# A change to a kernel

A Trainium2 kernel in Tile for eight cores. Each change is traced through the code before it is run; then its result is given, and at the end why.

## The inputs

From the reference program:

~~~python
kernel_name = 'mk_prb_d1_jaxref_r8_1775c2'
~~~

The reference program's inputs, by name, type and shape, before any split over the cores:

~~~text
L0_attn_hidden_states: bfloat16 [8, 256, 128]
L0_attn_Wq: bfloat16 [128, 128]
L0_attn_Wf: bfloat16 [128, 128]
L0_attn_Wi: bfloat16 [128, 128]
L0_attn_g_weight: bfloat16 [128]
L0_attn_Wo: bfloat16 [128, 128]
L0_ffn_centroids: bfloat16 [8, 128]
L0_ffn_Wp: bfloat16 [128, 128]
L0_ffn_bp: bfloat16 [128]
L0_ffn_W1: bfloat16 [8, 128, 512]
L0_ffn_b1: bfloat16 [8, 512]
L0_ffn_W2: bfloat16 [8, 512, 128]
L0_ffn_b2: bfloat16 [8, 128]
~~~

## The kernel

This version passes the check below.

~~~python
import math
import concourse.bass as bass
import concourse.tile as tile
from concourse import mybir
from concourse.libnrt import (
    PhysicalAddress,
    get_dma_mask_from_physical,
    logical_to_physical_core_id,
)
F32 = mybir.dt.float32
F16 = mybir.dt.float16
BF16 = mybir.dt.bfloat16
U32 = mybir.dt.uint32
ALU = mybir.AluOpType
ACT = mybir.ActivationFunctionType
ENG = mybir.EngineType
H = 8
DK = 16
D = 128
T = 256
E = 8
F = 512
PE_BIAS = (0, 1, 3)
NP = 8
def input_shard_spec():
    return {"L0_attn_hidden_states": (("core_a", "core_b", "hbm"), None, None)}
def kernel(tc: tile.TileContext, ins: dict, outs: list) -> None:
    nc = tc.nc
    out = outs[0]
    x_d = ins["L0_attn_hidden_states"]
    V, S, P, PE, SP = nc.vector, nc.scalar, nc.gpsimd, nc.tensor, nc.sync
    with (
        tc.sbuf_pool(name="const", bufs=1) as cp,
        tc.sbuf_pool(name="work", bufs=1) as wp,
        tc.tile_pool(name="dram", bufs=1, space=bass.MemoryType.DRAM) as drp,
        tc.psum_pool(name="ph", bufs=2) as php,
        tc.psum_pool(name="py", bufs=2) as pyp,
        tc.psum_pool(name="pd", bufs=2) as pdp,
        tc.psum_pool(name="pr", bufs=1) as prp,
        tc.psum_pool(name="po", bufs=1) as pop,
        tc.manual_schedule(engines={ENG.PE, ENG.Activation, ENG.DVE, ENG.Pool, ENG.SP}),
    ):
        x = cp.tile([128, 2, D], BF16, name="x")
        wf = cp.tile([D, D], BF16, name="wf")
        wq = cp.tile([D, D], BF16, name="wq")
        wi = cp.tile([D, D], BF16, name="wi")
        wo = cp.tile([D, D], BF16, name="wo")
        wpj = cp.tile([D, D], BF16, name="wpj")
        gw = cp.tile([D, 1], BF16, name="gw")
        bp = cp.tile([D, 1], BF16, name="bp")
        cen = cp.tile([128, D], BF16, name="cen")
        b1r = cp.tile([128, F], BF16, name="b1r")
        b2 = cp.tile([128, 2, D], BF16, name="b2")
        w1 = cp.tile([D, E, F], BF16, name="w1")
        w2 = cp.tile([128, E, 4, D], BF16, name="w2")
        land = cp.tile([128, 8, 2 * D], BF16, name="land")
        onesf = cp.tile([128, 128], F32, name="onesf")
        onesb = cp.tile([128, 1], BF16, name="onesb")
        identf = cp.tile([128, 128], F32, name="identf")
        identb = cp.tile([128, 128], BF16, name="identb")
        iden16 = cp.tile([128, 128], F16, name="iden16")
        bo = cp.tile([128, H], BF16, name="bo")
        pwn = cp.tile([128, 2], F32, name="pwn")
        pwh = cp.tile([128, 4], F32, name="pwh")
        epst = cp.tile([128, 1], F32, name="epst")
        iot = cp.tile([128, E], U32, name="iot")
        xT = cp.tile([D, T + 1], F16, name="xT")
        dx = cp.tile([D, T], F16, name="dx")
        wie = cp.tile([D, NP, H, DK], BF16, name="wie")
        dum = cp.tile([128, 512], BF16, name="dum")
        scr = cp.tile([128, 2], F32, name="scr")
        combp = wp.tile([128, 128], F32, name="combp")
        w1v = ins["L0_ffn_W1"].rearrange("e d f -> d e f")
        w2v = ins["L0_ffn_W2"].rearrange("e (p j) d -> p e j d", j=4)
        SP.dma_start(out=x[:], in_=x_d[0].rearrange("(p i) d -> p i d", i=2))
        V.memset(cen[:].bitcast(U32), 0)
        S.dma_start(out=cen[0:E, :], in_=ins["L0_ffn_centroids"][:, :])
        SP.dma_start(out=wi[:], in_=ins["L0_attn_Wi"][:, :])
        S.dma_start(out=wf[:], in_=ins["L0_attn_Wf"][:, :])
        V.memset(dum[:].bitcast(U32), 0)
        V.memset(epst[:], 1e-5)
        V.memset(xT[:, 0:1], 0.0)
        V.memset(land[:].bitcast(F32), 0.0)
        V.memset(onesb[:], 1.0)
        V.memset(b1r[:].bitcast(U32), 0)
        SP.dma_start(out=wpj[:], in_=ins["L0_ffn_Wp"][:, :])
        SP.dma_start(out=wq[:], in_=ins["L0_attn_Wq"][:, :])
        SP.dma_start(out=bp[:], in_=ins["L0_ffn_bp"][:].rearrange("(p o) -> p o", o=1))
        SP.dma_start(out=b1r[0:E, :], in_=ins["L0_ffn_b1"][:, :])
        SP.dma_start(out=w1[:, 0:1], in_=w1v[:, 0:1])
        SP.dma_start(out=w2[:, 0:1], in_=w2v[:, 0:1])
        SP.dma_start(out=w1[:, 1:3], in_=w1v[:, 1:3])
        SP.dma_start(out=w1[:, 3:5], in_=w1v[:, 3:5])
        SP.dma_start(out=w2[:, 1:5], in_=w2v[:, 1:5])
        P.memset(onesf[:], 1.0)
        P.affine_select(out=identf[:], in_=onesf[:], pattern=[[-1, 128]], compare_op=ALU.is_equal,
                        fill=0.0, base=0, channel_multiplier=1)
        P.tensor_copy(iden16[:], identf[:])
        P.tensor_copy(identb[:], identf[:])
        P.memset(pwn[:], -0.5)
        P.memset(pwh[:], 0.5)
        P.memset(bo[:], 0.125)
        P.affine_select(out=bo[:], in_=bo[:], pattern=[[-DK, H]], compare_op=ALU.is_ge,
                        fill=0.0, base=0, channel_multiplier=1)
        P.affine_select(out=bo[:], in_=bo[:], pattern=[[DK, H]], compare_op=ALU.is_ge,
                        fill=0.0, base=DK - 1, channel_multiplier=-1)
        P.iota(iot[:], pattern=[[1, E]], base=0, channel_multiplier=0)
        P.memset(b2[:].bitcast(U32), 0)
        qv = cp.tile([128, 2, D + 4], BF16, name="qv")
        left = 1e-5 * D
        for k in range(4):
            m, ex = math.frexp(left**0.5)
            c = math.floor(m * 256) / 256 * 2.0**ex if k < 3 else 0.0
            P.memset(qv[:, :, D + k : D + k + 1], c)
            left -= c * c
        P.memset(combp[:], 0.0)
        warm = php.tile([128, 512], F32, name="warm", tag="h")
        for n in [512] * 6 + [128] * 4:
            PE.matmul(warm[:, 0:n], lhsT=dum[:, 0:128], rhs=dum[:, 0:n], start=True, stop=True)
        cj = wp.tile([128, D], F16, name="cj")
        cs = wp.tile([128, 1], F32, name="cs")
        cm_ = wp.tile([128, 1], F32, name="cm_")
        ci = wp.tile([128, 1], F32, name="ci")
        csq = wp.tile([128, D], BF16, name="csq")
        wiv = wi[:].rearrange("d (h j) -> d j h", j=DK)
        def widen(c, eng):
            dst = wie[:, 4 * c : 4 * c + 4]
            src = wiv[:, 4 * c : 4 * c + 4].unsqueeze(3).to_broadcast([D, 4, H, DK])
            eng.tensor_copy(dst, src)
        st = wp.tile([128, 2, 6], F32, name="st")
        mv = wp.tile([128, 2, 2], F32, name="mv")
        for i in range(2):
            V.bn_stats(out=st[:, i], in_=x[:, i])
        for i in range(2):
            V.bn_aggr(out=mv[:, i], in_=st[:, i])
        V.scalar_tensor_tensor(csq[:], in0=cen[:], scalar=1.0, in1=cen[:], op0=ALU.mult, op1=ALU.mult, accum_out=cs[:])
        xc = wp.tile([128, 2, D], F16, name="xc")
        dg = wp.tile([128, 2, 128], F16, name="dg")
        rstd = wp.tile([128, 2], F32, name="rstd")
        for i in range(2):
            V.tensor_scalar(xc[:, i], x[:, i], mv[:, i, 0:1], None, op0=ALU.subtract)
        S.activation(rstd[:], mv[:, :, 1], ACT.Abs_reciprocal_sqrt, bias=epst[:])
        S.activation(scr[:, 1:2], epst[:], ACT.Gelu)
        widen(0, P)
        P.tensor_scalar(cm_[:], cs[:], 1e-14, None, op0=ALU.max)
        P.tensor_tensor(ci[:], cm_[:], pwn[:, 0:1], op=ALU.pow)
        P.tensor_scalar(ci[:], ci[:], 0.95, 1.0, op0=ALU.mult, op1=ALU.min)
        P.tensor_scalar(cj[:], cen[:], ci[:], None, op0=ALU.mult)
        widen(1, P)
        for i in range(2):
            V.tensor_scalar(dg[:, i], iden16[:], rstd[:, i : i + 1], None, op0=ALU.mult)
        xtp = [pop.tile([D, 128], F32, name="xtp0", tag="o"), pyp.tile([D, 128], F32, name="xtp1", tag="y")]
        for i in range(2):
            PE.matmul(xtp[i][:], lhsT=xc[:, i], rhs=dg[:, i], start=True, stop=True)
        rps = prp.tile([128, 5, 16], F32, name="rps", tag="r")
        PE.matmul(rps[:, 2, 0:8], lhsT=cs[:].to_broadcast([128, 128]), rhs=identf[:, 0:8], start=True, stop=True)
        xTt = xT[:, 1 : T + 1]
        xTi = [xT[:, 1 + i : T + 1 : 2] for i in range(2)]
        V.tensor_copy(xT[:, 1 : T + 1 : 2], xtp[0][:])
        V.tensor_copy(xT[:, 2 : T + 1 : 2], xtp[1][:])
        fps = pdp.tile([128, T], F32, name="fps", tag="d")
        for i in range(2):
            PE.matmul(fps[:, i::2], lhsT=wf[:], rhs=xTi[i], start=True, stop=True)
        V.tensor_tensor(dx[:], xT[:, 0:T], xTt, op=ALU.subtract)
        xp = pyp.tile([D, T], F32, name="xp", tag="y")
        PE.matmul(xp[:], lhsT=wpj[:], rhs=xTt, start=True, stop=True)
        dall = pop.tile([128, T], F32, name="dall", tag="o")
        tf = wp.tile([128, T], F32, name="tf")
        a = wp.tile([128, T], F32, name="a")
        tq = wp.tile([128, T], F32, name="tq")
        q = wp.tile([128, T], BF16, name="q")
        bpf = wp.tile([D, 1], F32, name="bpf")
        xps = wp.tile([D, T], F16, name="xps")
        xpq = wp.tile([D, T], BF16, name="xpq")
        dtiles = {}
        def dpair(j2):
            dps = pdp.tile([128, 2, T], F32, name="dps", tag="d")
            for jj in range(2):
                PE.matmul(dps[:, jj], lhsT=wie[:, 2 * j2 + jj].rearrange("d h k -> d (h k)"), rhs=dx[:],
                          start=True, stop=True)
            dtiles[j2] = dps
        us = wp.tile([128, DK, T], BF16, name="us")
        qus = wp.tile([128, DK, T], BF16, name="qus")
        dsb = wp.tile([128, T], F16, name="dsb")
        dram = drp.tile([128, T], F16, name="ddram")
        dd = wp.tile([128, DK - NP, T], F16, name="dd")
        def scan(j):
            src = dtiles[j // 2][:, j % 2] if j < NP else dd[:, j - NP]
            V.tensor_tensor_scan(us[:, j], src, a[:], 0.0, op0=ALU.add, op1=ALU.mult)
        def qmul(j, eng, n=1):
            if n == 1:
                eng.tensor_tensor(qus[:, j], us[:, j], q[:], op=ALU.mult)
            else:
                eng.tensor_tensor(qus[:, j : j + n], us[:, j : j + n],
                                  q[:].unsqueeze(1).to_broadcast([128, n, T]), op=ALU.mult)
        hps_of = {}
        hs = wp.tile([128, 2 * E, 2, T], BF16, name="hs")
        def mm1(n):
            e, h2 = divmod(n, 2)
            hps = php.tile([128, 2, T], F32, name="hps", tag="h")
            for k in range(2):
                j = 2 * h2 + k
                PE.matmul(hps[:, k], lhsT=w1[:, e, j::4], rhs=xTt, start=True, stop=n not in PE_BIAS)
                if n in PE_BIAS:
                    PE.matmul(hps[:, k], lhsT=b1r[:, j::4], rhs=identb[:, e : e + 1].to_broadcast([128, T]),
                              start=False, stop=True)
            hps_of[n] = hps
        def gelu(n):
            e, h2 = divmod(n, 2)
            if n in PE_BIAS:
                S.activation(hs[:, n], hps_of[n][:], ACT.Gelu)
                return
            for k in range(2):
                S.activation(hs[:, n, k], hps_of[n][:, k], ACT.Gelu,
                             bias=b1f[:, e, 2 * h2 + k : 2 * h2 + k + 1])
        yps = {}
        def mm2(n):
            e, h2 = divmod(n, 2)
            g = e // 2
            if n % 4 == 0:
                yps[g] = pyp.tile([128, 2, 2, D], F32, name="yps", tag="y")
            if n == 14:
                yps[4] = php.tile([128, 1, 2, D], F32, name="ylast", tag="h")
            dst = yps[4][:, 0] if e == 7 else yps[g][:, e % 2]
            first, last = (n % 2 == 0, n % 2 == 1) if e >= 6 else (n % 4 == 0, n % 4 == 3)
            for i in range(2):
                for k in range(2):
                    PE.matmul(dst[:, i], lhsT=hs[:, n, k, i::2], rhs=w2[:, e, 2 * h2 + k],
                              start=(first and i == 0 and k == 0),
                              stop=(last and i == 1 and k == 1), skip_group_check=True)
        otok = {}
        def open_otok(i, pool, tag):
            otok[i] = pool.tile([128, D + 4], F32, name="otok", tag=tag)
            PE.matmul(otok[i][:], lhsT=identb[:], rhs=qv[:, min(i, 1)], start=True, stop=False, skip_group_check=True)
        def red(j, ii=(0, 1, 2)):
            for i in ii:
                PE.matmul(otok[i][:, j:D:DK], lhsT=qus[:, j, min(i, 1) :: 2], rhs=bo[:], start=False,
                          stop=(j == DK - 1), skip_group_check=True)
        yc = wp.tile([128, E // 2, 2, 2, D], BF16, name="yc")
        def combine(u, eng, n=2):
            e = u // 2
            src = (yps[4][:] if e == 7 else yps[e // 2][:]).rearrange("p e i d -> p (e i) d")
            src = src[:, (u - 14 if e == 7 else u % 4) :][:, 0:n]
            dst = yc[:].rearrange("p g e i d -> p (g e i) d")[:, u : u + n]
            if eng is S:
                for k in range(n):
                    S.activation(dst[:, k], src[:, k], ACT.Copy, scale=combp[:, u + k : u + k + 1])
            else:
                eng.tensor_tensor(dst, src, combp[:, u : u + n].unsqueeze(2).to_broadcast([128, n, D]), op=ALU.mult)
        def gather(e):
            PE.matmul(rest_ps[:], lhsT=identb[:], rhs=yc[:, e // 2, e % 2].rearrange("p i d -> p (i d)"),
                      start=False, stop=(e == 6), skip_group_check=True)
        rt = wp.tile([128, 2, 9], F32, name="rt")
        ss = wp.tile([128, 2], F32, name="ss")
        sm = wp.tile([128, 2], F32, name="sm")
        xn2 = wp.tile([128, 2], F32, name="xn2")
        cn2 = wp.tile([128, E], F32, name="cn2")
        omc = wp.tile([128, E], F32, name="omc")
        base = wp.tile([128, 2, E], F32, name="base")
        df = wp.tile([128, 2, E], F32, name="df")
        dn = wp.tile([128, 2, E], F32, name="dn")
        na = wp.tile([128, 2, E], F32, name="na")
        mx = wp.tile([128, 2, 8], F32, name="mx")
        mi = wp.tile([128, 2, 8], U32, name="mi")
        ar = wp.tile([128, 2, 2], F32, name="ar")
        zm = wp.tile([128, 2, 2], F32, name="zm")
        z = wp.tile([128, 2, 2], F32, name="z")
        zs = wp.tile([128, 2], F32, name="zs")
        rc = wp.tile([128, 2], F32, name="rc")
        tw = wp.tile([128, 2, 2], F32, name="tw")
        cm = wp.tile([128, 2, 2, E], F32, name="cm")
        comb = combp[:, 0:16].rearrange("p (e i) -> p i e", i=2)
        cT = wp.tile([D, E], F16, name="cT")
        b1f = wp.tile([128, E, 4], F32, name="b1f")
        gwf = wp.tile([D, 1], F32, name="gwf")
        wog = wp.tile([D, D], BF16, name="wog")
        S.activation(bpf[:], bp[:], ACT.Copy)
        S.activation(tf[:], fps[:], ACT.Tanh, scale=0.5)
        S.activation(xps[:], xp[:], ACT.Identity, bias=bpf[:])
        S.activation(xpq[:], xp[:], ACT.Square, bias=bpf[:])
        V.tensor_scalar(cn2[:], rps[:, 2, 0:8], 0.9025, None, op0=ALU.min)
        V.tensor_scalar(omc[:], rps[:, 2, 0:8], 0.9025, 1.0, op0=ALU.min, op1=ALU.subtract)
        V.tensor_scalar(a[:], tf[:], 0.5, 0.5, op0=ALU.mult, op1=ALU.add)
        dpair(0)
        for j in range(4):
            PE.matmul(rps[:, 3 + j // 2, 8 * (j % 2) : 8 * (j % 2) + 8], lhsT=b1r[:, j::4], rhs=identb[:, 0:E],
                      start=True, stop=True)
        V.tensor_copy(b1f[:].rearrange("p e j -> p j e"), rps[:, 3:5].rearrange("p a (j e) -> p (a j) e", e=E))
        qps = pyp.tile([128, T], F32, name="qps", tag="y")
        PE.matmul(qps[:], lhsT=wq[:], rhs=xTt, start=True, stop=True)
        mm1(0)
        PE.matmul(dall[:], lhsT=wi[:], rhs=dx[:], start=True, stop=True)
        ctp = pdp.tile([D, 128], F16, name="ctp", tag="d")
        PE.transpose(ctp[:], cj[:], iden16[:])
        S.activation(tq[:], qps[:], ACT.Tanh, scale=0.5)
        for i in range(2):
            PE.matmul(rps[:, i, 0:1], lhsT=xpq[:, i::2], rhs=onesb[:], start=True, stop=True)
        scan(0)
        V.tensor_scalar(ss[:], rps[:, 0:2, 0], 1e-14, None, op0=ALU.max)
        V.tensor_scalar(xn2[:], rps[:, 0:2, 0], 0.9025, None, op0=ALU.min)
        mm1(1)
        gelu(0)
        S.activation(cT[:], ctp[:, 0:E], ACT.Copy)
        mm1(2)
        for i in range(2):
            PE.matmul(rps[:, i, 1:9], lhsT=xps[:, i::2], rhs=cT[:], start=True, stop=True)
        dpair(1)
        S.activation(dsb[:], dall[:], ACT.Copy)
        SP.dma_start(out=dram[:], in_=dsb[:])
        SP.dma_start(out=w1[:, 5:8], in_=w1v[:, 5:8])
        for i in range(2):
            SP.dma_start(out=b2[i : 16 : 2, i], in_=ins["L0_ffn_b2"][:, :])
        SP.dma_start(out=gw[:], in_=ins["L0_attn_g_weight"][:].rearrange("(p o) -> p o", o=1))
        SP.dma_start(out=wo[:], in_=ins["L0_attn_Wo"][:, :])
        src = dram[:].rearrange("(h j) t -> h j t", j=DK)[:, NP:].unsqueeze(1).to_broadcast([H, DK, DK - NP, T])
        for c in range(2):
            SP.dma_start(out=dd[:, 4 * c : 4 * c + 4], in_=src[:, :, 4 * c : 4 * c + 4])
            if c == 0:
                SP.dma_start(out=w2[:, 5:8], in_=w2v[:, 5:8])
        gelu(1)
        scan(1)
        V.scalar_tensor_tensor(dn[:], in0=xn2[:].unsqueeze(2).to_broadcast([128, 2, E]), scalar=1.0,
                               in1=omc[:].unsqueeze(1).to_broadcast([128, 2, E]), op0=ALU.subtract, op1=ALU.mult)
        V.scalar_tensor_tensor(q[:], in0=tq[:], scalar=1.0, in1=qps[:], op0=ALU.add, op1=ALU.mult)
        V.tensor_scalar(dn[:], dn[:], 1e-7, None, op0=ALU.add)
        V.tensor_copy(rt[:, :, 0:8], rps[:, 0:2, 1:9])
        P.tensor_tensor(sm[:], ss[:], pwn[:], op=ALU.pow)
        P.tensor_tensor(base[:], xn2[:].unsqueeze(2).to_broadcast([128, 2, E]),
                        cn2[:].unsqueeze(1).to_broadcast([128, 2, E]), op=ALU.add)
        P.tensor_scalar(sm[:], sm[:], -1.9, -2.0, op0=ALU.mult, op1=ALU.max)
        P.tensor_tensor(df[:], rt[:, :, 0:8], sm[:].unsqueeze(2).to_broadcast([128, 2, E]), op=ALU.mult)
        V.reciprocal(dn[:], dn[:])
        P.tensor_tensor(df[:], df[:], base[:], op=ALU.add)
        P.tensor_tensor(df[:], df[:], dn[:], op=ALU.mult)
        P.tensor_scalar(na[:], df[:], 5e-8, -2.0, op0=ALU.max, op1=ALU.mult)
        qmul(0, P)
        dpair(2)
        scan(2)
        gelu(2)
        scan(3)
        for i in range(2):
            V.max(out=mx[:, i], in_=na[:, i])
        V.max_index(out=mi[:, 0], in_max=mx[:, 0], in_values=na[:, 0])
        V.scalar_tensor_tensor(zm[:], in0=mx[:, :, 0:2], scalar=-2.0, in1=mx[:, :, 0:2], op0=ALU.add, op1=ALU.mult)
        V.max_index(out=mi[:, 1], in_max=mx[:, 1], in_values=na[:, 1])
        P.tensor_scalar(ar[:], mx[:, :, 0:2], -1.0, 1.0, op0=ALU.mult, op1=ALU.add)
        P.tensor_tensor(z[:], zm[:], pwh[:].rearrange("p (a b) -> p a b", a=2), op=ALU.pow)
        mm1(3)
        mm2(0)
        gelu(3)
        mm1(4)
        vq = pop.tile([128, 2, D + H], F32, name="vq", tag="o")
        for i in range(2):
            PE.matmul(vq[:, i, 0:D], lhsT=xTi[i], rhs=wi[:], start=True, stop=True)
        for i in range(2):
            PE.matmul(vq[:, i, D:], lhsT=q[:, i::2], rhs=bo[:], start=True, stop=True)
        sqs = wp.tile([128, 2, H], F32, name="sqs")
        mm2(1)
        scan(4)
        V.tensor_tensor(cm[:], iot[:].unsqueeze(1).unsqueeze(1).to_broadcast([128, 2, 2, E]),
                        mi[:, :, 0:2].unsqueeze(3).to_broadcast([128, 2, 2, E]), op=ALU.is_equal)
        P.tensor_tensor(z[:], z[:], ar[:], op=ALU.add)
        P.tensor_tensor(zs[:], z[:, :, 0], z[:, :, 1], op=ALU.add)
        gelu(4)
        S.activation(sqs[:], vq[:, :, D:], ACT.Copy)
        scan(5)
        mm1(5)
        dpair(3)
        gelu(5)
        mm1(6)
        mm2(2)
        mm2(3)
        scan(6)
        V.reciprocal(rc[:], zs[:])
        V.tensor_tensor(qv[:, :, 0:D].rearrange("p i (h j) -> p i h j", j=DK),
                        vq[:, :, 0:D].rearrange("p i (h j) -> p i h j", j=DK),
                        sqs[:].unsqueeze(3).to_broadcast([128, 2, H, DK]), op=ALU.mult)
        for k in range(2):
            V.tensor_tensor(tw[:, :, k], rc[:], z[:, :, 1 - k], op=ALU.mult)
        V.tensor_scalar(gwf[:], gw[:], D**0.5, None, op0=ALU.mult)
        for j in (1, 2):
            qmul(j, P)
        V.tensor_tensor(cm[:], cm[:], tw[:].unsqueeze(3).to_broadcast([128, 2, 2, E]), op=ALU.mult)
        P.tensor_tensor(comb, cm[:, :, 0], cm[:, :, 1], op=ALU.add)
        for j in (3, 4):
            qmul(j, P)
        scan(7)
        gelu(6)
        qmul(5, P)
        qmul(6, P)
        mm1(7)
        mm2(4)
        qmul(7, P)
        gelu(7)
        scan(8)
        combine(0, V, 4)
        mm1(8)
        mm2(5)
        qmul(8, P)
        gelu(8)
        mm1(9)
        mm2(6)
        scan(9)
        qmul(9, P)
        gelu(9)
        mm1(10)
        mm2(7)
        combine(4, V, 3)
        scan(10)
        qmul(10, P)
        gelu(10)
        mm1(11)
        cbp = prp.tile([128, 128], F32, name="cbp", tag="r")
        PE.transpose(cbp[:], combp[:], identf[:])
        open_otok(0, pop, "o")
        open_otok(1, pdp, "d")
        open_otok(2, pdp, "d")
        red(0)
        red(1)
        cbT = wp.tile([128, 128], BF16, name="cbT")
        scan(11)
        qmul(11, P)
        gelu(11)
        S.activation(cbT[:], cbp[:], ACT.Copy)
        mm1(12)
        mm2(8)
        red(2)
        red(3)
        red(4)
        gelu(12)
        mm1(13)
        mm2(9)
        rest_ps = prp.tile([128, T], F32, name="rest_ps", tag="r")
        PE.matmul(rest_ps[:], lhsT=identb[:], rhs=x[:].rearrange("p i d -> p (i d)"),
                  start=True, stop=False, skip_group_check=True)
        for i in range(2):
            PE.matmul(rest_ps[:, 128 * i : 128 * i + 128], lhsT=cbT[:], rhs=b2[:, i], start=False, stop=False,
                      skip_group_check=True)
        scan(12)
        qmul(12, P)
        gelu(13)
        combine(7, S, 1)
        mm1(14)
        mm2(10)
        gather(0)
        gather(1)
        scan(13)
        gelu(14)
        mm1(15)
        mm2(11)
        gather(2)
        red(5)
        red(6)
        red(7)
        mm2(12)
        scan(14)
        gelu(15)
        combine(8, S, 2)
        combine(10, S, 2)
        mm2(13)
        red(8)
        red(9)
        red(10)
        mm2(14)
        gather(3)
        mm2(15)
        red(11)
        combine(12, S, 2)
        scan(15)
        qmul(13, V)
        qmul(14, V)
        qmul(15, V)
        combine(14, V)
        red(12)
        red(13)
        red(14)
        red(15)
        for e in (4, 5, 7, 6):
            gather(e)
        osb = wp.tile([128, 2, D + 4], BF16, name="osb")
        osq = wp.tile([128, 2, D + 4], BF16, name="osq")
        os2 = wp.tile([128, 2], F32, name="os2")
        rs = wp.tile([128, 2], F32, name="rs")
        S.activation(osq[:, 1], otok[2][:], ACT.Square, accum_out=os2[:, 1:2])
        S.activation(wog[:], wo[:], ACT.Copy, scale=gwf[:])
        V.tensor_copy(osb[:, 1, 0:D], otok[1][:, 0:D])
        V.tensor_copy(osb[:, 0], otok[0][:])
        V.scalar_tensor_tensor(osq[:, 0], in0=osb[:, 0], scalar=1.0, in1=osb[:, 0], op0=ALU.mult, op1=ALU.mult,
                               accum_out=os2[:, 0:1])
        with tc.collective(replica_groups=[list(range(8))], shared_outs=[land[:]], sems=1) as cc:
            for i in (1, 0):
                P.tensor_tensor(rs[:, i : i + 1], os2[:, i : i + 1], pwn[:, 0:1], op=ALU.pow)
            rest = wp.tile([128, T], F32, name="rest")
            S.activation(rest[:], rest_ps[:], ACT.Copy)
            otp = {}
            oT = wp.tile([D, 2, 128], BF16, name="oT")
            aps = {}
            for i in (1, 0):
                otp[i] = pyp.tile([D, 128], BF16, name="otp", tag="y")
                PE.transpose(otp[i][:], osb[:, i, 0:D], identb[:])
                V.tensor_copy(oT[:, i], otp[i][:])
            for i, pool, tag in ((1, php, "h"), (0, pop, "o")):
                aps[i] = pool.tile([128, D], F32, name="aps", tag=tag)
                PE.matmul(aps[i][:], lhsT=oT[:, i], rhs=wog[:], start=True, stop=True)
            mine = wp.tile([128, 2, D], BF16, name="mine")
            for i in (1, 0):
                V.scalar_tensor_tensor(mine[:, i], in0=aps[i][:], scalar=rs[:, i : i + 1],
                                       in1=rest[:, D * i : D * i + D], op0=ALU.mult, op1=ALU.add)
            outv = out.rearrange("r (p i) d -> p r (i d)", i=2)
            mine_f = mine[:].rearrange("p i d -> p (i d)")
            SP.dma_start(out=outv[:, 0], in_=mine_f)
            for arm in tc.SwitchCoreId([mybir.EngineType.Pool]):
                rank = arm.logical % 8
                base = arm.logical - rank
                root = logical_to_physical_core_id(base, arm.node_id_4, trn_type="TRN2")
                phys = int(arm) % 128
                if rank == 0:
                    total = 0
                    for r in range(1, 8):
                        src = logical_to_physical_core_id(base + r, arm.node_id_4, trn_type="TRN2")
                        total += bin(get_dma_mask_from_physical(src, root)).count("1")
                    cc.wait_entry_barrier(synchronizes=[land[:]])
                    cc.wait_inc(cc.sems[0], total, acquire=[land[:]])
                else:
                    pa = PhysicalAddress.from_phys(root, node_id=arm.node_id_4)
                    cc.remote_dma(land[:, rank, :], mine_f, remote_sem=cc.sems[0], pid=pa.pnc,
                                  routing_id=pa.rid, dma_engine_mask=get_dma_mask_from_physical(phys, root))
        SP.dma_start(out=outv[:, 1:8], in_=land[:, 1:8])
~~~

## The check

Each version is built for the chip and then run in the instruction-level simulator with its race detector on. The run must end, and the outputs must be finite and agree with the reference within bounds. A version can fail by a data race, a semaphore race, a deadlock, NaN or inf, wrong values, a read of memory that it has not written, or a refusal by the build. The simulator fills memory that was never written with NaN and refuses most reads of bytes that still belong to an earlier tile. Tile gives a tile its slot at its first write; tiles of one tag take their slots in the order in which the code first writes them, while other ready work may be reordered; a deadlock over slots is found when the kernel is built.

## Change 1, to the kernel above

~~~diff
--- before.py
+++ after.py
@@ -70,6 +70,9 @@
         dum = cp.tile([128, 512], BF16, name="dum")
         scr = cp.tile([128, 2], F32, name="scr")
         combp = wp.tile([128, 128], F32, name="combp")
+        dsb = wp.tile([128, T + 2], F16, name="dsb")
+        ax = wp.tile([128, 3, T + 2], F32, name="ax")
+        dd = wp.tile([128, DK - NP, T + 2], F16, name="dd")
         w1v = ins["L0_ffn_W1"].rearrange("e d f -> d e f")
         w2v = ins["L0_ffn_W2"].rearrange("e (p j) d -> p e j d", j=4)
         SP.dma_start(out=x[:], in_=x_d[0].rearrange("(p i) d -> p i d", i=2))
@@ -82,6 +85,7 @@
         V.memset(xT[:, 0:1], 0.0)
         V.memset(land[:].bitcast(F32), 0.0)
         V.memset(onesb[:], 1.0)
+        V.memset(ax[:, :, 0:2], 0.0)
         V.memset(b1r[:].bitcast(U32), 0)
         SP.dma_start(out=wpj[:], in_=ins["L0_ffn_Wp"][:, :])
         SP.dma_start(out=wq[:], in_=ins["L0_attn_Wq"][:, :])
@@ -114,6 +118,7 @@
             P.memset(qv[:, :, D + k : D + k + 1], c)
             left -= c * c
         P.memset(combp[:], 0.0)
+        P.memset(dsb[:, 0:2], 0.0)
         warm = php.tile([128, 512], F32, name="warm", tag="h")
         for n in [512] * 6 + [128] * 4:
             PE.matmul(warm[:, 0:n], lhsT=dum[:, 0:128], rhs=dum[:, 0:n], start=True, stop=True)
@@ -166,7 +171,7 @@
         PE.matmul(xp[:], lhsT=wpj[:], rhs=xTt, start=True, stop=True)
         dall = pop.tile([128, T], F32, name="dall", tag="o")
         tf = wp.tile([128, T], F32, name="tf")
-        a = wp.tile([128, T], F32, name="a")
+        a = ax[:, 0, 2:]
         tq = wp.tile([128, T], F32, name="tq")
         q = wp.tile([128, T], BF16, name="q")
         bpf = wp.tile([D, 1], F32, name="bpf")
@@ -179,19 +184,21 @@
                 PE.matmul(dps[:, jj], lhsT=wie[:, 2 * j2 + jj].rearrange("d h k -> d (h k)"), rhs=dx[:],
                           start=True, stop=True)
             dtiles[j2] = dps
-        us = wp.tile([128, DK, T], BF16, name="us")
+        us = wp.tile([128, DK, T + 2], BF16, name="us")
         qus = wp.tile([128, DK, T], BF16, name="qus")
-        dsb = wp.tile([128, T], F16, name="dsb")
-        dram = drp.tile([128, T], F16, name="ddram")
-        dd = wp.tile([128, DK - NP, T], F16, name="dd")
-        def scan(j):
-            src = dtiles[j // 2][:, j % 2] if j < NP else dd[:, j - NP]
-            V.tensor_tensor_scan(us[:, j], src, a[:], 0.0, op0=ALU.add, op1=ALU.mult)
+        dram = drp.tile([128, T + 2], F16, name="ddram")
+        def scan(j, n=1):
+            if j < NP:
+                V.tensor_tensor_scan(us[:, j, 2:], dtiles[j // 2][:, j % 2], a, 0.0, op0=ALU.add, op1=ALU.mult)
+            else:
+                u, d, r = [v.rearrange("p n t -> p (n t)") for v in
+                           (us[:, j : j + n], dd[:, j - NP : j - NP + n], ax[:, 0:n])]
+                V.tensor_tensor_scan(u, d, r, 0.0, op0=ALU.add, op1=ALU.mult)
         def qmul(j, eng, n=1):
             if n == 1:
-                eng.tensor_tensor(qus[:, j], us[:, j], q[:], op=ALU.mult)
+                eng.tensor_tensor(qus[:, j], us[:, j, 2:], q[:], op=ALU.mult)
             else:
-                eng.tensor_tensor(qus[:, j : j + n], us[:, j : j + n],
+                eng.tensor_tensor(qus[:, j : j + n], us[:, j : j + n, 2:],
                                   q[:].unsqueeze(1).to_broadcast([128, n, T]), op=ALU.mult)
         hps_of = {}
         hs = wp.tile([128, 2 * E, 2, T], BF16, name="hs")
@@ -280,8 +287,9 @@
         S.activation(xpq[:], xp[:], ACT.Square, bias=bpf[:])
         V.tensor_scalar(cn2[:], rps[:, 2, 0:8], 0.9025, None, op0=ALU.min)
         V.tensor_scalar(omc[:], rps[:, 2, 0:8], 0.9025, 1.0, op0=ALU.min, op1=ALU.subtract)
-        V.tensor_scalar(a[:], tf[:], 0.5, 0.5, op0=ALU.mult, op1=ALU.add)
+        V.tensor_scalar(a, tf[:], 0.5, 0.5, op0=ALU.mult, op1=ALU.add)
         dpair(0)
+        P.tensor_copy(ax[:, 1:, 2:], a.unsqueeze(1).to_broadcast([128, 2, T]))
         for j in range(4):
             PE.matmul(rps[:, 3 + j // 2, 8 * (j % 2) : 8 * (j % 2) + 8], lhsT=b1r[:, j::4], rhs=identb[:, 0:E],
                       start=True, stop=True)
@@ -305,14 +313,14 @@
         for i in range(2):
             PE.matmul(rps[:, i, 1:9], lhsT=xps[:, i::2], rhs=cT[:], start=True, stop=True)
         dpair(1)
-        S.activation(dsb[:], dall[:], ACT.Copy)
+        S.activation(dsb[:, 2:], dall[:], ACT.Copy)
         SP.dma_start(out=dram[:], in_=dsb[:])
         SP.dma_start(out=w1[:, 5:8], in_=w1v[:, 5:8])
         for i in range(2):
             SP.dma_start(out=b2[i : 16 : 2, i], in_=ins["L0_ffn_b2"][:, :])
         SP.dma_start(out=gw[:], in_=ins["L0_attn_g_weight"][:].rearrange("(p o) -> p o", o=1))
         SP.dma_start(out=wo[:], in_=ins["L0_attn_Wo"][:, :])
-        src = dram[:].rearrange("(h j) t -> h j t", j=DK)[:, NP:].unsqueeze(1).to_broadcast([H, DK, DK - NP, T])
+        src = dram[:].rearrange("(h j) t -> h j t", j=DK)[:, NP:].unsqueeze(1).to_broadcast([H, DK, DK - NP, T + 2])
         for c in range(2):
             SP.dma_start(out=dd[:, 4 * c : 4 * c + 4], in_=src[:, :, 4 * c : 4 * c + 4])
             if c == 0:
@@ -378,36 +386,32 @@
         for k in range(2):
             V.tensor_tensor(tw[:, :, k], rc[:], z[:, :, 1 - k], op=ALU.mult)
         V.tensor_scalar(gwf[:], gw[:], D**0.5, None, op0=ALU.mult)
-        for j in (1, 2):
-            qmul(j, P)
+        qmul(1, P, 2)
         V.tensor_tensor(cm[:], cm[:], tw[:].unsqueeze(3).to_broadcast([128, 2, 2, E]), op=ALU.mult)
         P.tensor_tensor(comb, cm[:, :, 0], cm[:, :, 1], op=ALU.add)
-        for j in (3, 4):
-            qmul(j, P)
+        for j in (3, 5):
+            qmul(j, P, 2)
         scan(7)
+        combine(0, V, 4)
+        scan(8, 2)
+        qmul(7, P, 2)
         gelu(6)
-        qmul(5, P)
-        qmul(6, P)
         mm1(7)
         mm2(4)
-        qmul(7, P)
         gelu(7)
-        scan(8)
-        combine(0, V, 4)
         mm1(8)
         mm2(5)
-        qmul(8, P)
         gelu(8)
         mm1(9)
         mm2(6)
-        scan(9)
-        qmul(9, P)
         gelu(9)
+        qmul(9, P, 2)
         mm1(10)
         mm2(7)
         combine(4, V, 3)
-        scan(10)
-        qmul(10, P)
+        scan(10, 3)
+        scan(13, 3)
+        qmul(11, P, 2)
         gelu(10)
         mm1(11)
         cbp = prp.tile([128, 128], F32, name="cbp", tag="r")
@@ -418,8 +422,6 @@
         red(0)
         red(1)
         cbT = wp.tile([128, 128], BF16, name="cbT")
-        scan(11)
-        qmul(11, P)
         gelu(11)
         S.activation(cbT[:], cbp[:], ACT.Copy)
         mm1(12)
@@ -436,15 +438,12 @@
         for i in range(2):
             PE.matmul(rest_ps[:, 128 * i : 128 * i + 128], lhsT=cbT[:], rhs=b2[:, i], start=False, stop=False,
                       skip_group_check=True)
-        scan(12)
-        qmul(12, P)
         gelu(13)
         combine(7, S, 1)
         mm1(14)
         mm2(10)
         gather(0)
         gather(1)
-        scan(13)
         gelu(14)
         mm1(15)
         mm2(11)
@@ -453,7 +452,6 @@
         red(6)
         red(7)
         mm2(12)
-        scan(14)
         gelu(15)
         combine(8, S, 2)
         combine(10, S, 2)
@@ -466,10 +464,7 @@
         mm2(15)
         red(11)
         combine(12, S, 2)
-        scan(15)
-        qmul(13, V)
-        qmul(14, V)
-        qmul(15, V)
+        qmul(13, V, 3)
         combine(14, V)
         red(12)
         red(13)
~~~

### Trace

1. The diff, hunk by hunk.
 - `dsb` and `dd` move up and become [128, 258] and [128, 8, 258] F16. A new `ax` [128, 3, 258] F32 appears.
 - `V.memset(ax[:, :, 0:2], 0.0)` and `P.memset(dsb[:, 0:2], 0.0)` are added.
 - `a` becomes the view `ax[:, 0, 2:]`.
 - `us` becomes [128, 16, 258], `dram` [128, 258]. `scan(j, n)` flattens n rows for j >= 8. `qmul` reads `us[..., 2:]`.
 - The write of `a` is kept, and `P.tensor_copy(ax[:, 1:, 2:], ...)` follows `dpair(0)`.
 - `dsb[:, 2:]` receives `dall`. The broadcast source for `dd` has T + 2 columns.
 - The scans and qmuls from row 1 up are regrouped and moved.
 - Later single scans and qmuls are removed, and `qmul(13, V, 3)` replaces three calls.
 No PSUM tag, semaphore or collective line changes.

2. Space. `ax` takes 3096 bytes where `a` took 1024. `us` grows by 64 bytes, `dd` by 32 and `dsb` by 4. That is about 2.2 KB per partition. The largest tiles here are `hs` at 16 KiB, `w1` and `w2` at 8 KiB each, and `us` and `qus` at about 8 KiB each, against the 208 KiB or so that the Trainium skill's SBUF page gives as usable. Growth is small.

3. Does one flattened scan reset between rows? The recurrence is state = (d + state) * a. For `scan(8, 2)` the flat length is 516. Columns 0 and 1 have a = 0, so state becomes 0. Columns 2 to 257 are row 8. Columns 258 and 259 are the pads of the second row of `ax`, again 0, so state returns to 0 before row 9. The d value in a pad must be finite, since 0 times NaN is NaN. `P.memset(dsb[:, 0:2], 0.0)` supplies it, `dram` takes the whole of `dsb`, and `dd` takes all 258 columns. The arithmetic matches a fresh initial value of 0.0 per row.

4. Who writes `ax`? V.memset writes the pads of all three rows. `V.tensor_scalar(a, tf[:], ...)` writes row 0, columns 2 to 257. `P.tensor_copy` writes rows 1 and 2 from that. The scans with n = 2 or 3 come after it in the code, and the Pool-to-Vector dependency is through tracked tiles. The Pool copy touches SBUF only, so no PSUM rule is met. Rows 0 to n - 1 with n at most 3 stay in bounds.

5. Shapes of the DMA. `src` is [8, 16, 8, 258] with row pitch 258, and each chunk takes 4 rows, giving 128 partitions by 4 by 258, equal to `dd[:, 4c : 4c + 4]`. The writer of `dram` precedes both reads. `scan(8, 2)` uses `dd` rows 0 and 1, `scan(10, 3)` rows 2 to 4, and `scan(13, 3)` rows 5 to 7. Each is covered by the two chunks. For j < 8 the scan writes `us[:, j, 2:]`, and the qmul reads the same 256 columns, so the unwritten pads of rows 0 to 7 are not read.

6. Row coverage of scans against qmuls, in code order.
 - `qmul(0, P)` after `scan(0)`.
 - `qmul(1, P, 2)` reads rows 1 and 2; `scan(1)` and `scan(2)` stand earlier.
 - `qmul(3, P, 2)` and `qmul(5, P, 2)` read rows 3 to 6; scans 3 to 6 stand earlier, with `scan(6)` before the V.reciprocal of `zs`.
 - `scan(7)`, `combine(0, V, 4)`, `scan(8, 2)` write rows 7, 8, 9. `qmul(7, P, 2)` reads rows 7 and 8, both written.
 - `gelu(9)`, then `qmul(9, P, 2)`, which reads `us[:, 9:11, 2:]`, rows 9 and 10.
 - Only after it come `mm1(10)`, `mm2(7)`, `combine(4, V, 3)` and `scan(10, 3)`, which writes rows 10, 11 and 12.
 - `qmul(11, P, 2)` and `qmul(13, V, 3)` read rows 11 to 15 after `scan(13, 3)`.

7. Does any earlier line write row 10 of `us`? The only writer of `us` is `scan`. Calls before `qmul(9, P, 2)` are j = 0 to 7 singly and `scan(8, 2)`, which covers `us[:, 8:10]`, that is rows 8 and 9. There is no memset of `us`. Row 10 has no writer before this read.

8. Could scheduling put `scan(10, 3)` first? Dependencies follow the order in which the code names the accesses. The read of row 10 precedes the write, so the later scan is ordered behind the read, as a write after a read. The Pool instruction therefore has only the scans of rows 8 and 9 and `q` to wait for, and it takes row 10 as it lies. The pair is ordered, so this is no race, and there is no cycle of waits.

9. What lies there? `us` is a tile of `wp` with bufs=1 and its own name, so its slot is not shared with an earlier tile of that tag. The bytes of row 10 are unwritten and hold the simulator's NaN fill. `qus[:, 10]` is not recomputed: `qmul(11, P, 2)` starts at row 11. `red(10)` would carry the bad row into columns 10, 26, ... of every `otok` tile and from there to the output.

10. Remaining places. `combine(0, V, 4)` still follows the Pool write of `comb`. `combine(4, V, 3)` keeps its position behind `mm2(7)`. The Vector queue now runs `scan(8, 2)` earlier, but its `dd` data comes from SP DMAs issued long before, and nothing in those DMAs waits on the later Vector work. `qmul(13, V, 3)` has `us`, broadcast `q` and `qus`, all in SBUF with start partition 0, so the Vector rule on quadrants is not touched.

11. Weighing. The padding and the merged recurrence hold up. The one fault is certain on every schedule: `qmul(9, P, 2)` consumes row 10 before `scan(10, 3)` produces it. The root event is a read of never-written SBUF; NaN in the outputs is its consequence. The forecast is a failure on that read, with a NaN report the nearest alternative.

Verdict before the run: it reads memory that it has not written, or goes out of bounds (chance of passing: 3 in 100).

### Result

The version read memory that it had not written, or went out of bounds.

~~~text
concourse.bass_interp.WorkerFailure: Worker process crashed during simulation: 1 (exit code 1), 2 (exit code 1), 3 (exit code 1), 4 (exit code 1), 5 (exit code 1), 6 (exit code 1), 7 (exit code 1), 8 (exit code 1)
Worker 1 raised RuntimeError: Attempt to read data for sbuf tensor us_250 (id: 56) accessed memory that's partially uninitialized
(The other workers' errors are in this exception's `raised`, and on stderr.)
~~~

## Trying a fix

Steps 6 to 9 found it. The tensor us in the message is the tile that `qmul(9, P, 2)` reads at rows 9 and 10; "partially uninitialized" fits row 9 written, row 10 not. The read has to follow `scan(10, 3)`; moving it keeps both groupings.

~~~diff
--- before.py
+++ after.py
@@ -406,9 +406,9 @@
         mm2(6)
         gelu(9)
-        qmul(9, P, 2)
         mm1(10)
         mm2(7)
         combine(4, V, 3)
         scan(10, 3)
+        qmul(9, P, 2)
         scan(13, 3)
         qmul(11, P, 2)
~~~

Row 9 comes from `scan(8, 2)` and row 10 from `scan(10, 3)`, both now ahead of the read; `red(9)` and `red(10)` stand far below. No tile or byte is added. Pool now waits for Vector work behind `mm2(7)`, and no PE line up to there needs the moved product, so no cycle arises. The remaining risk is a fault in the padded scans that the crash hid; their zero resets hold on recount. Chance of passing: 93 in 100.

The patched version passed the check.

The pass confirms that placing `qmul(9, P, 2)` below `scan(10, 3)` cures the unwritten read and that the check finds no second fault behind it; the patched version was not run on a chip. Both groupings stay. Given up is the overlap of row 9's product with `combine(4, V, 3)`. Splitting the read, with row 9 left in place and row 10 below, would also order it, untested.

## Why change 1 failed

Dependencies follow the order in which the code names the accesses, so a read takes only what lines above it have written. That comes from how Tile traces the code; that such a read fails comes from the check's stated refusal of unwritten bytes. Before the change each `qmul(j, ...)` stood below its own `scan(j)`. A chip would be harmed (not run): Pool would multiply leftover SBUF bytes into `qus[:, 10]`.

The trace in hindsight. The forecast was right. Steps 7 and 8 decided it, and both hold: the list of writers above the read ends with rows 8 and 9, and the later scan cannot overtake the read.

Step 5 holds: `scan(10, 3)` does use `dd` rows 2 to 4 and `scan(13, 3)` rows 5 to 7.

Step 9 says the bad row goes into "columns 10, 26, ..."; `otok[i][:, j:D:DK]` with j = 10 and DK = 16 gives exactly those.

Step 2's growth recounts: 2072 + 64 + 32 + 4 = 2172 bytes.

Step 1 overstates one hunk: the scans of rows 1 to 7 stay single and keep their order; only the scans from row 8 up and the qmuls from row 1 up are regrouped. The verdict does not rest on it.

Step 10 says that the Vector queue runs `scan(8, 2)` earlier. It stands earlier in the code, but among the Vector instructions row 8's scan moves from above `combine(0, V, 4)` to below it, and row 9's stays below it. The verdict does not rest on that either.

The patched version's pass bears out, in the simulator, the zero-pad reset of step 3, the broadcast shapes of step 5 and the moved scans of step 10.

To carry over. When single-row calls are merged into multi-row calls and moved, list for each merged read every row it covers and find, for each of those rows, a call above it that writes the row. Here the reader's group 9 to 10 straddled the writers' groups 8 to 9 and 10 to 12.
